# A change to a kernel

A Trainium2 kernel in Tile for eight cores. Each change is traced through the code before it is run; then its result is given, and at the end why.

## The inputs

From the reference program:

~~~python
kernel_name = 'mk_xattn_ffn_d1_seqx_r4_076a68'
~~~

The reference program's inputs, by name, type and shape, before any split over the cores:

~~~text
x: bfloat16 [4, 512, 1024]
ctx_4096: bfloat16 [4, 64, 1024]
L0_xattn_Wq: bfloat16 [1536, 1024]
L0_xattn_Wk: bfloat16 [384, 1024]
L0_xattn_Wv: bfloat16 [384, 1024]
L0_xattn_Wo: bfloat16 [1024, 1536]
L0_ffn_gate_w: bfloat16 [1024, 8]
L0_ffn_up_w: bfloat16 [1024, 2048]
L0_ffn_down_w: bfloat16 [2048, 1024]
L0_ffn_fc1_w: bfloat16 [1024, 512]
L0_ffn_fc2_w: bfloat16 [512, 1024]
L0_ffn_expert_w: bfloat16 [512, 512]
L0_ffn_ln_gamma: bfloat16 [1024]
L0_ffn_ln_beta: bfloat16 [1024]
~~~

## The kernel

This version passes the check below.

~~~python
from concourse import mybir
import concourse.bass as bass
from concourse.masks import make_identity
from concourse.replica_groups import get_cc_xor_peer_info
BF = mybir.dt.bfloat16
F32 = mybir.dt.float32
I32 = mybir.dt.int32
ALU = mybir.AluOpType
AF = mybir.ActivationFunctionType
POOL = mybir.EngineType.Pool
PE, SP = mybir.EngineType.PE, mybir.EngineType.SP
EPS = 1e-5
SCALE = 96.0 ** -0.5
ALL = [list(range(8))]
ARMS = 256
def input_shard_spec():
    return {
        "x": (("core_a", "core_b"), "hbm", None),
        "ctx_4096": (("core_a", "core_b"), None, None),
    }
def route(arm, xor):
    p = get_cc_xor_peer_info(arm.logical, xor, node_id_4=arm.node_id_4)
    return dict(pid=p.peer_pid, routing_id=p.peer_routing_id, dma_engine_mask=p.peer_dma_mask)
def kernel(tc, ins, outs):
    nc = tc.nc
    x, ctx = ins["x"], ins["ctx_4096"]
    Wq, Wk, Wv, Wo = (ins["L0_xattn_" + n] for n in ("Wq", "Wk", "Wv", "Wo"))
    gate_w, up_w, down_w, fc1_w, fc2_w, exp_w, gamma, beta = (
        ins["L0_ffn_" + n]
        for n in ("gate_w", "up_w", "down_w", "fc1_w", "fc2_w", "expert_w", "ln_gamma", "ln_beta")
    )
    out = outs[0]
    with (
        tc.sbuf_pool(name="w", bufs=1) as wp,
        tc.sbuf_pool(name="a", bufs=1) as ap,
        tc.sbuf_pool(name="t", bufs=2) as tp,
        tc.psum_pool(name="psb", bufs=2) as psb,
        tc.psum_pool(name="pss", bufs=4) as pss,
        tc.manual_schedule(engines={PE, SP}),
    ):
        wsrc = wp.tile([128, 512], BF, name="wsrc")
        nc.vector.memset(wsrc[:], 0.0)
        eps = wp.tile([128, 1], F32, name="eps")
        nc.vector.memset(eps[:], EPS)
        warm = pss.tile([128, 512], F32, name="sm")
        for _ in range(11):
            nc.tensor.matmul(warm[:], lhsT=wsrc[:, :128], rhs=wsrc[:], start=True, stop=True)
        wdst = wp.tile([128, 1], F32, name="wdst")
        nc.scalar.activation(wdst[:], eps[:], AF.Sqrt)
        xo = ap.tile([128, 2, 1024], BF, name="xo")
        for t in range(2):
            nc.sync.dma_start(out=xo[:, t, :], in_=x[0, t * 128 : t * 128 + 128, :])
        hT = ap.tile([128, 8, 320], BF, name="hT")
        nc.sync.dma_start_transpose(out=hT[:, :, 256:320], in_=ctx[0])
        def load_T(w, rows, name, tag=None, width=None, cuts=()):
            n = w.shape[1] // 128
            full = wp.tile([128, width or n * rows], BF, name=name, tag=tag or name)
            t = full[:, : n * rows].rearrange("p (k r) -> p k r", r=rows)
            wfull[name] = full
            for a, b in zip((0,) + cuts, cuts + (rows,)):
                nc.sync.dma_start_transpose(out=t[:, :, a:b], in_=w[a:b, :])
                marks.append(t[0:1, 0, b - 1 : b])
            return t
        def load_N(w, name, pieces=1, tag=None):
            n = w.shape[0] // 128
            t = wp.tile([128, n, w.shape[1]], BF, name=name, tag=tag or name)
            for i in range(pieces):
                a, b = i * n // pieces, (i + 1) * n // pieces
                nc.sync.dma_start(out=t[:, a:b, :], in_=w[a * 128 : b * 128, :].rearrange("(k p) n -> p k n", p=128))
            return t
        wfull, marks = {}, []
        WkT = load_T(Wk, 384, "WkT")
        WvT = load_T(Wv, 384, "WvT")
        WqT = load_T(Wq, 1536, "WqT", tag="bigA", width=16384, cuts=(384, 768))
        ident = wp.tile([128, 128], BF, name="ident")
        make_identity(nc, ident[:])
        ones = wp.tile([128, 128], BF, name="ones")
        nc.gpsimd.memset(ones[:], 1.0)
        V = nc.vector
        def rsqrt(var, r):
            nc.scalar.activation(r, var, AF.Sqrt, bias=eps[:, 0:1])
            V.reciprocal(r, r)
        def ln_stats(srcs):
            st = tp.tile([128, len(srcs), 6], F32, name="st")
            for i, s in enumerate(srcs):
                V.bn_stats(out=st[:, i, :], in_=s)
            mv = tp.tile([128, 2], F32, name="mv")
            V.bn_aggr(out=mv[:], in_=st[:].rearrange("p a b -> p (a b)"))
            r = tp.tile([128, 1], F32, name="r")
            rsqrt(mv[:, 1:2], r[:])
            return mv, r
        cnt = [0]
        def evac(o, i):
            cnt[0] += 1
            (nc.vector.tensor_copy if cnt[0] % 2 else nc.scalar.copy)(o, i)
        def ln(src):
            mv, r = ln_stats([src[:, :512], src[:, 512:]])
            xn = tp.tile([128, 1024], BF, name="xn")
            V.tensor_scalar(
                out=xn[:], in0=src, scalar1=mv[:, 0:1], scalar2=r[:, 0:1], op0=ALU.subtract, op1=ALU.mult
            )
            return xn
        def tr(xn, dst, cp=evac):
            for g in range(2):
                pt = pss.tile([128, 4, 128], BF, name="sm")
                for j in range(4):
                    nc.tensor.transpose(pt[:, j, :], xn[:, (4 * g + j) * 128 : (4 * g + j + 1) * 128], ident[:])
                cp(dst[:, 4 * g : 4 * g + 4, :], pt[:])
        for t in range(2):
            tr(ln(xo[:, t, :]), hT[:, :, t * 128 : (t + 1) * 128])
        PIECES = [(0, 0, 96, 0, 0), (0, 96, 32, 1, 0), (1, 0, 32, 1, 32), (1, 32, 32, 1, 64), (1, 64, 64, 2, 0),
                  (2, 0, 32, 2, 64), (2, 32, 32, 3, 0), (2, 64, 32, 3, 32), (2, 96, 32, 3, 64)]
        def proj96(WT, base, dst, n, w, dve):
            ps = pss.tile([128, 512], F32, name="sm")
            for k in range(8):
                nc.tensor.matmul(
                    ps[:, :n],
                    lhsT=WT[:, k, base + 128 * w : base + 128 * w + 128],
                    rhs=hT[:, k, 0:n],
                    start=(k == 0),
                    stop=(k == 7),
                )
            for tl, p0, c, h, d0 in PIECES:
                if tl == w:
                    (nc.vector.tensor_copy if h in dve else nc.scalar.copy)(dst[d0 : d0 + c, h, 0:n], ps[p0 : p0 + c, :n])
        kT = ap.tile([96, 4, 320], BF, name="kT")
        kO = ap.tile([96, 4, 320], BF, name="kO")
        vT = ap.tile([128, 2, 4, 97], BF, name="vT")
        vO = ap.tile([128, 2, 4, 97], BF, name="vO")
        vC = ap.tile([128, 4, 97], BF, name="vC")
        for w in range(3):
            proj96(WkT, 0, kT, 320, w, (0, 2))
        nc.gpsimd.memset(vT[:, :, :, 96:97], 1.0)
        nc.gpsimd.memset(vC[:], 0.0)
        for g in range(4):
            lo = 64 * (g % 2)
            nc.gpsimd.memset(vC[lo : lo + 64, g, 96:97], 1.0)
        for t in range(2):
            ps = pss.tile([128, 512], F32, name="sm")
            for k in range(8):
                nc.tensor.matmul(
                    ps[:, :384], lhsT=hT[:, k, t * 128 : (t + 1) * 128], rhs=WvT[:, k, :], start=(k == 0), stop=(k == 7)
                )
            evac(vT[:, t, :, 0:96], ps[:, :384].rearrange("p (h d) -> p h d", d=96))
        ps = pss.tile([128, 512], F32, name="sm")
        for k in range(8):
            for j in range(2):
                nc.tensor.matmul(
                    ps[64 * j : 64 * j + 64, :384],
                    lhsT=hT[:, k, 256:320],
                    rhs=WvT[:, k, :],
                    start=(k == 0),
                    stop=(k == 7),
                )
        for j in range(2):
            evac(
                vC[64 * j : 64 * j + 64, j::2, 0:96],
                ps[64 * j : 64 * j + 64, :384].rearrange("p (h d) -> p h d", d=96)[:, j::2, :],
            )
        for m in marks:
            nc.gpsimd.tensor_copy(kO[0:1, 0, 0:1], m[0:1])
        with tc.collective(replica_groups=ALL, shared_outs=[kO[:], vO[:]], sems=2, alternate_barrier_sems=True) as cc:
            for arm in tc.SwitchCoreId([POOL], n=ARMS):
                r = route(arm, 1)
                n = r["dma_engine_mask"].bit_count()
                cc.remote_dma(kO[:], kT[:], remote_sem=cc.sems[0], **r)
                cc.remote_dma(vO[:], vT[:], remote_sem=cc.sems[1], **r)
                cc.wait_inc(cc.sems[0], n, acquire=[kO[:]])
                cc.wait_inc(cc.sems[1], n, acquire=[vO[:]])
        wfull["WoT"] = wp.tile([128, 16384], BF, name="WoT", tag="bigB")
        WoT = wfull["WoT"][:, :12288].rearrange("p (k r) -> p k r", r=1024)
        nc.gpsimd.tensor_copy(WoT[0:1, 0, 0:1], kO[0:1, 0, 0:1])
        nc.gpsimd.tensor_copy(WoT[0:1, 0, 0:1], vO[0:1, 0, 0, 0:1])
        for a in (0, 512):
            nc.sync.dma_start_transpose(out=WoT[:, :, a : a + 512], in_=Wo[a : a + 512, :])
        nc.gpsimd.memset(wfull["WoT"][:, 12288:16384], 0.0)
        up = wp.tile([128, 8, 2048], BF, name="up")
        fc1 = wp.tile([128, 8, 512], BF, name="fc1")
        nc.sync.dma_start(out=fc1[:], in_=fc1_w[:, :].rearrange("(k p) n -> p k n", p=128))
        gw = load_N(gate_w, "gw")
        for i in range(2):
            nc.sync.dma_start(
                out=up[:, 4 * i : 4 * i + 4, :], in_=up_w[512 * i : 512 * i + 512, :].rearrange("(k p) n -> p k n", p=128)
            )
        ex = load_N(exp_w, "ex")
        fc2 = load_N(fc2_w, "fc2")
        gb = wp.tile([128, 2, 1024], BF, name="gb", tag="WvT")
        gam, bet = gb[:, 0, :], gb[:, 1, :]
        gs = {f: ap.tile([128, 1024 // f], BF, name="gs%d" % f) for f in (2, 4)}
        nc.sync.dma_start(out=gam, in_=gamma[:].unsqueeze(0).to_broadcast([128, 1024]))
        nc.sync.dma_start(out=bet, in_=beta[:].unsqueeze(0).to_broadcast([128, 1024]))
        for f, g in gs.items():
            n, w = 128 // f, 1024 // f
            for j in range(f):
                nc.sync.dma_start(
                    out=g[n * j : n * j + n, :], in_=gamma[w * j : w * j + w].unsqueeze(0).to_broadcast([n, w])
                )
        dn = load_N(down_w, "dn", 2, tag="bigA")
        qT = ap.tile([128, 16, 256], BF, name="qT")[0:96]
        oT = ap.tile([128, 12, 256], BF, name="oT")
        P, PT, OB = {}, {}, {}
        def Q(g, w):
            proj96(WqT, 384 * g, qT[:, 4 * g : 4 * g + 4, :], 256, w, ((0, 2), (0, 1, 2), range(4), range(4))[g])
        def S(g, t):
            if t % 2 == 0:
                P[g, t // 2] = tp.tile([128, 2, 1024], BF, name="P", bufs=6)
            src = kT if t < 2 else kO
            ps = psb.tile([128, 2, 512], F32, name="big")
            for j in range(2):
                nc.tensor.matmul(
                    ps[:, j, :],
                    lhsT=src[:, g, (t % 2) * 128 : (t % 2) * 128 + 128],
                    rhs=qT[:, 4 * g + 2 * j : 4 * g + 2 * j + 2, :],
                    start=True,
                    stop=True,
                )
            nc.scalar.activation(P[g, t // 2][:, t % 2, :], ps[:].rearrange("p a b -> p (a b)"), AF.Exp, scale=SCALE)
        def T(g0):
            pt = PT[g0] = PT[g0 + 1] = tp.tile([128, 1024], BF, name="pt")
            ps = psb.tile([128, 2, 512], F32, name="big")
            for j in range(2):
                for g in range(2):
                    nc.tensor.matmul(
                        ps[64 * g : 64 * g + 64, j, :],
                        lhsT=kT[:, g0 + g, 256:320],
                        rhs=qT[:, 4 * (g0 + g) + 2 * j : 4 * (g0 + g) + 2 * j + 2, :],
                        start=True,
                        stop=True,
                    )
            nc.scalar.activation(pt[:], ps[:].rearrange("p a b -> p (a b)"), AF.Exp, scale=SCALE)
        def AV(g, q):
            ps = pss.tile([128, 512], F32, name="sm")
            for h in range(4):
                c0 = h * 256 + q * 128
                o = ps[:, h * 97 : h * 97 + 97]
                for t in range(4):
                    vv = (vT if t < 2 else vO)[:, t % 2, g, :]
                    nc.tensor.matmul(
                        o, lhsT=P[g, t // 2][:, t % 2, c0 : c0 + 128], rhs=vv, start=(t == 0), stop=False
                    )
                nc.tensor.matmul(o, lhsT=PT[g][:, c0 : c0 + 128], rhs=vC[:, g, :], start=False, stop=True)
            pv = ps[:, 0:388].rearrange("p (h d) -> p h d", d=97)
            rc = tp.tile([128, 4, 1], F32, name="rc")
            nc.vector.reciprocal(rc[:], pv[:, :, 96:97])
            ob = OB[g, q] = tp.tile([128, 384], BF, name="ob", bufs=3)
            nc.vector.tensor_tensor(
                out=ob[:].rearrange("p (h d) -> p h d", d=96),
                in0=pv[:, :, 0:96],
                in1=rc[:].to_broadcast([128, 4, 96]),
                op=ALU.mult,
            )
        def OT(g, q):
            pt2 = pss.tile([128, 3, 128], BF, name="sm")
            for j in range(3):
                nc.tensor.transpose(pt2[:, j, :], OB[g, q][:, 128 * j : 128 * j + 128], ident[:])
            V.tensor_copy(oT[:, 3 * g : 3 * g + 3, q * 128 : q * 128 + 128], pt2[:])
        Q(0, 0), Q(0, 1), Q(0, 2)
        Q(1, 0), Q(1, 1), S(0, 0), Q(1, 2), S(0, 1)
        Q(2, 0), T(0), Q(2, 1), S(0, 2), Q(2, 2), S(0, 3)
        S(1, 0), S(1, 1), AV(0, 0), S(1, 2), AV(0, 1), OT(0, 0), S(1, 3), OT(0, 1)
        S(2, 0), Q(3, 0), S(2, 1), Q(3, 1), S(2, 2), Q(3, 2), S(2, 3), AV(1, 0), T(2), AV(1, 1)
        S(3, 0), OT(1, 0), S(3, 1), AV(2, 0), S(3, 2), OT(1, 1), S(3, 3), AV(2, 1), OT(2, 0), AV(3, 0), OT(2, 1), AV(3, 1)
        x1 = [tp.tile([128, 1024], F32, name="x1", tag="P", bufs=6) for _ in range(2)]
        nT = ap.tile([128, 8, 256], BF, name="nT", tag="hT")
        rwb = ap.tile([128, 256], F32, name="rwb")
        xn2 = [None, None]
        def wo(q, ps, n, cs):
            for c in cs:
                nc.tensor.matmul(
                    ps,
                    lhsT=oT[:, c, q * 128 : q * 128 + 128],
                    rhs=WoT[:, c, n * 512 : n * 512 + 512],
                    start=(c == 0),
                    stop=(c == 11),
                )
        st2 = [tp.tile([128, 2, 6], F32, name="st2") for _ in range(2)]
        def add_x(q, ps, n):
            cs = slice(n * 512, n * 512 + 512)
            V.tensor_tensor(out=x1[q][:, cs], in0=ps, in1=xo[:, q, cs], op=ALU.add)
            V.bn_stats(out=st2[q][:, n, :], in_=x1[q][:, cs])
        def ln2(q):
            mv = tp.tile([128, 2], F32, name="mv")
            V.bn_aggr(out=mv[:], in_=st2[q][:].rearrange("p a b -> p (a b)"))
            r = tp.tile([128, 1], F32, name="r")
            rsqrt(mv[:, 1:2], r[:])
            xn2[q] = tp.tile([128, 1024], BF, name="xn")
            V.tensor_scalar(
                out=xn2[q][:], in0=x1[q][:], scalar1=mv[:, 0:1], scalar2=r[:, 0:1], op0=ALU.subtract, op1=ALU.mult
            )
        def bank():
            return psb.tile([128, 2, 512], F32, name="big")[:, 0, :]
        pw = [bank(), bank()]
        wo(0, pw[0], 0, range(9))
        wo(0, pw[1], 1, range(3))
        OT(3, 0)
        wo(0, pw[1], 1, range(3, 6))
        wo(0, pw[0], 0, range(9, 12))
        add_x(0, pw[0], 0)
        OT(3, 1)
        wo(0, pw[1], 1, range(6, 12))
        add_x(0, pw[1], 1)
        ln2(0)
        pw = [bank(), bank()]
        for c in range(0, 8, 4):
            for n in range(2):
                wo(1, pw[n], n, range(c, c + 4))
        tr(xn2[0], nT[:, :, 0:128])
        for n in range(2):
            wo(1, pw[n], n, range(8, 12))
        for n in range(2):
            add_x(1, pw[n], n)
        ln2(1)
        ev = wfull["WoT"]
        GROUPS = [(0, 1), (128, 2), (192, 4), (224, 4)]
        sizes = [8192 // f for _, f in GROUPS]
        evs = [
            ev[:, sum(sizes[:i]) : sum(sizes[: i + 1])].rearrange("p (s c) -> p s c", s=8) for i in range(4)
        ]
        xe = wp.tile([128, 2, 4, 256], BF, name="xe", tag="WkT")
        xl, eo = xe[:, 0], xe[:, 1]
        xbc = ap.tile([128, 2048], BF, name="xbc", tag="qT")
        res = [xbc[:, sum(sizes[:i]) // 8 : sum(sizes[: i + 1]) // 8] for i in range(4)]
        pms = {}
        for f in (2, 4):
            n = 128 // f
            pms[f] = ap.tile([128, 128], F32, name="pm%d" % f)
            for i in range(f):
                for j in range(f):
                    nc.gpsimd.tensor_scalar(
                        out=pms[f][n * i : n * i + n, n * j : n * j + n],
                        in0=ident[n * i : n * i + n, n * i : n * i + n],
                        scalar1=1.0 / f,
                        scalar2=None,
                        op0=ALU.mult,
                    )
        def residual(i):
            r0, f = GROUPS[i]
            n, w, t, p = 128 // f, 1024 // f, r0 // 128, r0 % 128
            for j in range(f):
                nc.gpsimd.tensor_tensor(
                    out=res[i][n * j : n * j + n, :],
                    in0=x1[t][p : p + n, w * j : w * j + w],
                    in1=bet[p : p + n, w * j : w * j + w],
                    op=ALU.add,
                )
        def gate(q):
            rows = slice(q * 128, q * 128 + 128)
            ps = pss.tile([128, 512], F32, name="sm")
            for k in range(8):
                nc.tensor.matmul(ps[:, :8], lhsT=nT[:, k, rows], rhs=gw[:, k, :], start=(k == 0), stop=(k == 7))
            m8 = tp.tile([128, 8], F32, name="m8")
            V.max(out=m8[:], in_=ps[:, :8])
            rw = tp.tile([128, 1], F32, name="rw")
            V.tensor_tensor(out=rw[:], in0=m8[:, 0:1], in1=m8[:, 1:2], op=ALU.add)
            dg = tp.tile([128, 2, 128], BF, name="dg")
            V.tensor_scalar(out=dg[:, 0, :], in0=ident[:], scalar1=rw[:, 0:1], scalar2=None, op0=ALU.mult)
            V.scalar_tensor_tensor(
                out=dg[:, 1, :], in0=ident[:], scalar=rw[:, 0:1], in1=dg[:, 0, :], op0=ALU.mult, op1=ALU.subtract
            )
            return dg
        def lat1(q):
            rows = slice(q * 128, q * 128 + 128)
            ps = pss.tile([128, 4, 128], F32, name="sm")
            for m in range(4):
                for k in range(8):
                    nc.tensor.matmul(
                        ps[:, m, :],
                        lhsT=fc1[:, k, m * 128 : m * 128 + 128],
                        rhs=nT[:, k, rows],
                        start=(k == 0),
                        stop=(k == 7),
                    )
            nc.scalar.copy(xl[:, :, rows], ps[:])
        def lat2(q, dg):
            rows = slice(q * 128, q * 128 + 128)
            ps2 = pss.tile([128, 512], F32, name="sm")
            for j in range(2):
                nc.tensor.matmul(ps2[:, :128], lhsT=ones[:], rhs=dg[:, j, :], start=(j == 0), stop=(j == 1))
            nc.scalar.copy(rwb[:, rows], ps2[:, :128])
            ps = pss.tile([128, 4, 128], F32, name="sm")
            for m in range(4):
                for k in range(4):
                    nc.tensor.matmul(
                        ps[:, m, :],
                        lhsT=ex[:, k, m * 128 : m * 128 + 128],
                        rhs=xl[:, k, rows],
                        start=(k == 0),
                        stop=(k == 3),
                    )
            V.tensor_tensor(
                out=eo[:, :, rows],
                in0=ps[:],
                in1=rwb[:, rows].unsqueeze(1).to_broadcast([128, 4, 128]),
                op=ALU.mult,
            )
        def upj(q, h, i4):
            rows = slice(q * 128, q * 128 + 128)
            ps = pss.tile([128, 4, 128], F32, name="sm")
            for i in range(4):
                for k in range(8):
                    nc.tensor.matmul(
                        ps[:, i, :],
                        lhsT=up[:, k, (4 * i4 + i) * 128 : (4 * i4 + i + 1) * 128],
                        rhs=nT[:, k, rows],
                        start=(k == 0),
                        stop=(k == 7),
                    )
            r = tp.tile([128, 4, 128], BF, name="relu")
            nc.scalar.activation(r[:], ps[:], AF.Relu)
            V.tensor_tensor(out=h[:, 4 * i4 : 4 * i4 + 4, :], in0=r[:], in1=r[:], op=ALU.mult)
        def out_rows(i):
            r0, f = GROUPS[i]
            n, w, t, p = 128 // f, 1024 // f, r0 // 128, r0 % 128
            halves = 2 if f == 1 else 1
            w2 = 512 if f == 1 else w
            st = tp.tile([128, 2, 6], F32, name="st")
            pp = []
            for b in range(halves):
                ps = pss.tile([128, 512], F32, name="sm")
                for m in range(20):
                    l, wt = (eo[:, m, r0 : r0 + n], fc2[:, m, :]) if m < 4 else (h[t][:, m - 4, p : p + n], dn[:, m - 4, :])
                    for j in range(f):
                        nc.tensor.matmul(
                            ps[n * j : n * j + n, :w2],
                            lhsT=l,
                            rhs=wt[:, (b + j) * w2 : (b + j + 1) * w2],
                            start=(m == 0),
                            stop=(m == 19),
                            **({"tile_position": (0, n * j)} if f == 4 else {}),
                        )
                V.bn_stats(out=st[:, b, :], in_=ps[:, :w2])
                pp.append(ps)
            return st, pp, w2
        def finish(i, st, pp, w2):
            f = GROUPS[i][1]
            mv = tp.tile([128, 3], F32, name="mv3")
            V.bn_aggr(out=mv[:, 0:2], in_=st[:, 0 : len(pp), :].rearrange("p a b -> p (a b)"))
            var, mean, gm = mv[:, 1:2], mv[:, 0:1], gam
            if f > 1:
                gm = gs[f]
                V.scalar_tensor_tensor(out=var, in0=mean, scalar=mean, in1=var, op0=ALU.mult, op1=ALU.add)
                V.tensor_scalar(out=mv[:, 2:3], in0=mean, scalar1=-1.0, scalar2=None, op0=ALU.mult)
                pc = pss.tile([128, 512], F32, name="sm")
                nc.tensor.matmul(pc[:, 0:3], lhsT=pms[f][:], rhs=mv[:], start=True, stop=True)
                d = tp.tile([128, 4], F32, name="d")
                V.tensor_copy(d[:, 0:3], pc[:, 0:3])
                V.scalar_tensor_tensor(
                    out=d[:, 3:4], in0=d[:, 0:1], scalar=d[:, 2:3], in1=d[:, 1:2], op0=ALU.mult, op1=ALU.add
                )
                mean, var = d[:, 0:1], d[:, 3:4]
            r = tp.tile([128, 1], F32, name="r")
            t1 = []
            for b, ps in enumerate(pp):
                z = tp.tile([128, 512], BF, name="z")
                V.scalar_tensor_tensor(
                    out=z[:, :w2], in0=ps[:, :w2], scalar=mean, in1=gm[:, b * w2 : b * w2 + w2], op0=ALU.subtract, op1=ALU.mult
                )
                t1.append(z)
            rsqrt(var, r[:])
            for b, z in enumerate(t1):
                cs = slice(b * w2, b * w2 + w2)
                V.scalar_tensor_tensor(
                    out=evs[i][:, 0, cs], in0=z[:, :w2], scalar=r[:, 0:1], in1=res[i][:, cs], op0=ALU.mult, op1=ALU.add
                )
        def send(cc, i):
            view = evs[i]
            for arm in tc.SwitchCoreId([POOL], n=ARMS):
                rank = arm.logical % 8
                if rank:
                    cc.remote_dma(view[:, rank, :], view[:, 0, :], remote_sem=cc.sems[i], **route(arm, rank))
                else:
                    if i == 0:
                        cc.wait_entry_barrier(synchronizes=[ev[:]])
                    total = sum(route(arm, s)["dma_engine_mask"].bit_count() for s in range(1, 8))
                    cc.wait_inc(cc.sems[i], total, acquire=[view[:, 1:8, :]])
        dst = out[:, :, :].rearrange("b (hh r) c -> r (b hh) c", hh=2)
        def store(i):
            r0, f = GROUPS[i]
            n, w = 128 // f, 1024 // f
            for j in range(f):
                (nc.scalar if i == 3 and j % 2 else nc.sync).dma_start(
                    out=dst[r0 : r0 + n, :, w * j : w * j + w], in_=evs[i][n * j : n * j + n]
                )
        h = [tp.tile([128, 16, 128], BF, name="h", tag="P", bufs=6) for _ in range(2)]
        residual(0)
        for i in range(1, 4):
            residual(i)
        with tc.collective(replica_groups=ALL, shared_outs=[ev[:]], sems=4, alternate_barrier_sems=True) as cc:
            dg = gate(0)
            lat1(0), upj(0, h[0], 0), upj(0, h[0], 1)
            tr(xn2[1], nT[:, :, 128:256])
            lat2(0, dg)
            upj(0, h[0], 2), upj(0, h[0], 3)
            dg = gate(1)
            lat1(1)
            y = out_rows(0)
            upj(1, h[1], 0)
            finish(0, *y)
            send(cc, 0), store(0)
            lat2(1, dg)
            for i4 in range(1, 4):
                upj(1, h[1], i4)
            for i in range(1, 4):
                finish(i, *out_rows(i))
                send(cc, i), store(i)
~~~

## The check

Each version is built for the chip and then run in the instruction-level simulator with its race detector on. The run must end, and the outputs must be finite and agree with the reference within bounds. A version can fail by a data race, a semaphore race, a deadlock, NaN or inf, wrong values, a read of memory that it has not written, or a refusal by the build. The simulator fills memory that was never written with NaN and refuses most reads of bytes that still belong to an earlier tile. Tile gives a tile its slot at its first write; tiles of one tag take their slots in the order in which the code first writes them, while other ready work may be reordered; a deadlock over slots is found when the kernel is built.

## Change 1, to the kernel above

~~~diff
--- before.py
+++ after.py
@@ -13,6 +13,7 @@
 SCALE = 96.0 ** -0.5
 ALL = [list(range(8))]
 ARMS = 256
+SAFE_LO, SAFE_HI = 1e30, 1e-30
 def input_shard_spec():
     return {
         "x": (("core_a", "core_b"), "hbm", None),
@@ -74,6 +75,8 @@
         WqT = load_T(Wq, 1536, "WqT", tag="bigA", width=16384, cuts=(384, 768))
         ident = wp.tile([128, 128], BF, name="ident")
         make_identity(nc, ident[:])
+        onef = wp.tile([128, 1], F32, name="onef")
+        nc.vector.memset(onef[:], 1.0)
         ones = wp.tile([128, 128], BF, name="ones")
         nc.gpsimd.memset(ones[:], 1.0)
         V = nc.vector
@@ -198,6 +201,7 @@
         dn = load_N(down_w, "dn", 2, tag="bigA")
         qT = ap.tile([128, 16, 256], BF, name="qT")[0:96]
         oT = ap.tile([128, 12, 256], BF, name="oT")
+        rcs = ap.tile([128, 32], F32, name="rcs")
         P, PT, OB = {}, {}, {}
         def Q(g, w):
             proj96(WqT, 384 * g, qT[:, 4 * g : 4 * g + 4, :], 256, w, ((0, 2), (0, 1, 2), range(4), range(4))[g])
@@ -240,13 +244,13 @@
                     )
                 nc.tensor.matmul(o, lhsT=PT[g][:, c0 : c0 + 128], rhs=vC[:, g, :], start=False, stop=True)
             pv = ps[:, 0:388].rearrange("p (h d) -> p h d", d=97)
-            rc = tp.tile([128, 4, 1], F32, name="rc")
-            nc.vector.reciprocal(rc[:], pv[:, :, 96:97])
+            rc = rcs[:, 8 * g + 4 * q : 8 * g + 4 * q + 4].unsqueeze(2)
+            nc.vector.reciprocal(rc, pv[:, :, 96:97])
             ob = OB[g, q] = tp.tile([128, 384], BF, name="ob", bufs=3)
             nc.vector.tensor_tensor(
                 out=ob[:].rearrange("p (h d) -> p h d", d=96),
                 in0=pv[:, :, 0:96],
-                in1=rc[:].to_broadcast([128, 4, 96]),
+                in1=rc.to_broadcast([128, 4, 96]),
                 op=ALU.mult,
             )
         def OT(g, q):
@@ -260,6 +264,54 @@
         S(1, 0), S(1, 1), AV(0, 0), S(1, 2), AV(0, 1), OT(0, 0), S(1, 3), OT(0, 1)
         S(2, 0), Q(3, 0), S(2, 1), Q(3, 1), S(2, 2), Q(3, 2), S(2, 3), AV(1, 0), T(2), AV(1, 1)
         S(3, 0), OT(1, 0), S(3, 1), AV(2, 0), S(3, 2), OT(1, 1), S(3, 3), AV(2, 1), OT(2, 0), AV(3, 0), OT(2, 1), AV(3, 1)
+        okm = ap.tile([128, 2, 32], F32, name="okm")
+        bad = ap.tile([1, 1], I32, name="bad")
+        def guard():
+            V.tensor_scalar(out=okm[:, 0, :], in0=rcs[:], scalar1=SAFE_LO, scalar2=None, op0=ALU.is_gt)
+            V.scalar_tensor_tensor(
+                out=okm[:, 1, :], in0=rcs[:], scalar=SAFE_HI, in1=okm[:, 0, :], op0=ALU.is_lt, op1=ALU.mult
+            )
+        def guard_sum():
+            ps = pss.tile([128, 512], F32, name="sm")
+            nc.tensor.matmul(ps[0:1, 0:32], lhsT=onef[:], rhs=okm[:, 1, :], start=True, stop=True)
+            n = tp.tile([1, 1], F32, name="nok")
+            V.tensor_reduce(out=n[:], in_=ps[0:1, 0:32], axis=mybir.AxisListType.X, op=ALU.add)
+            V.tensor_scalar(out=bad[:], in0=n[:], scalar1=4095.5, scalar2=None, op0=ALU.is_lt)
+        def exact_attention():
+            for g in range(4):
+                for q in range(2):
+                    ob = OB[g, q] = tp.tile([128, 384], BF, name="ob", bufs=3)
+                    for h in range(4):
+                        ps = [pss.tile([128, 512], F32, name="sm") for _ in range(2)]
+                        ql = qT[:, 4 * g + h, q * 128 : q * 128 + 128]
+                        nc.tensor.matmul(ps[0][:, :320], lhsT=ql, rhs=kT[:, g, :], start=True, stop=True)
+                        nc.tensor.matmul(ps[1][:, :256], lhsT=ql, rhs=kO[:, g, 0:256], start=True, stop=True)
+                        mx = tp.tile([128, 3], F32, name="mx")
+                        V.tensor_reduce(out=mx[:, 0:1], in_=ps[0][:, :320], axis=mybir.AxisListType.X, op=ALU.max)
+                        V.tensor_reduce(out=mx[:, 1:2], in_=ps[1][:, :256], axis=mybir.AxisListType.X, op=ALU.max)
+                        V.tensor_tensor(out=mx[:, 2:3], in0=mx[:, 0:1], in1=mx[:, 1:2], op=ALU.max)
+                        V.tensor_scalar(out=mx[:, 2:3], in0=mx[:, 2:3], scalar1=-SCALE, scalar2=None, op0=ALU.mult)
+                        pf = tp.tile([128, 2048], BF, name="pf", tag="P", bufs=6)
+                        p, pT = pf[:, 0:640], pf[:, 640:1280].rearrange("p (t q) -> p t q", t=5)
+                        c = 256 + 64 * (g % 2)
+                        V.memset(p[:, 256:384], 0.0)
+                        for o, i in ((p[:, 0:256], ps[0][:, :256]), (p[:, c : c + 64], ps[0][:, 256:320]), (p[:, 384:640], ps[1][:, :256])):
+                            nc.scalar.activation(o, i, AF.Exp, bias=mx[:, 2:3], scale=SCALE)
+                        for t0, n in ((0, 3), (3, 2)):
+                            pt = pss.tile([128, 4, 128], BF, name="sm")
+                            for t in range(n):
+                                nc.tensor.transpose(pt[:, t, :], p[:, (t0 + t) * 128 : (t0 + t + 1) * 128], ident[:])
+                            V.tensor_copy(pT[:, t0 : t0 + n, :], pt[:, 0:n, :])
+                        po = pss.tile([128, 512], F32, name="sm")
+                        vs = (vT[:, 0, g, :], vT[:, 1, g, :], vC[:, g, :], vO[:, 0, g, :], vO[:, 1, g, :])
+                        for t, v in enumerate(vs):
+                            nc.tensor.matmul(po[:, :97], lhsT=pT[:, t, :], rhs=v, start=(t == 0), stop=(t == 4))
+                        rc = tp.tile([128, 1], F32, name="rc1")
+                        V.reciprocal(rc[:], po[:, 96:97])
+                        V.tensor_scalar(
+                            out=ob[:, 96 * h : 96 * h + 96], in0=po[:, 0:96], scalar1=rc[:, 0:1], scalar2=None, op0=ALU.mult
+                        )
+                    OT(g, q)
         x1 = [tp.tile([128, 1024], F32, name="x1", tag="P", bufs=6) for _ in range(2)]
         nT = ap.tile([128, 8, 256], BF, name="nT", tag="hT")
         rwb = ap.tile([128, 256], F32, name="rwb")
@@ -290,23 +342,30 @@
         def bank():
             return psb.tile([128, 2, 512], F32, name="big")[:, 0, :]
         pw = [bank(), bank()]
+        guard()
         wo(0, pw[0], 0, range(9))
         wo(0, pw[1], 1, range(3))
         OT(3, 0)
+        guard_sum()
         wo(0, pw[1], 1, range(3, 6))
         wo(0, pw[0], 0, range(9, 12))
-        add_x(0, pw[0], 0)
         OT(3, 1)
         wo(0, pw[1], 1, range(6, 12))
-        add_x(0, pw[1], 1)
+        flag = nc.values_load(bad[:], min_val=0, max_val=1)
+        with tc.If(flag == 1):
+            exact_attention()
+            for n in range(2):
+                wo(0, pw[n], n, range(12))
+        for n in range(2):
+            add_x(0, pw[n], n)
         ln2(0)
         pw = [bank(), bank()]
-        for c in range(0, 8, 4):
+        for c in range(0, 10, 5):
             for n in range(2):
-                wo(1, pw[n], n, range(c, c + 4))
+                wo(1, pw[n], n, range(c, c + 5))
         tr(xn2[0], nT[:, :, 0:128])
         for n in range(2):
-            wo(1, pw[n], n, range(8, 12))
+            wo(1, pw[n], n, range(10, 12))
         for n in range(2):
             add_x(1, pw[n], n)
         ln2(1)
~~~

### Trace

1. The diff, hunk by hunk.
 - Constants: `SAFE_LO, SAFE_HI = 1e30, 1e-30`.
 - `onef`, [128,1] fp32 in `wp`, filled by a vector memset.
 - `rcs`, [128,32] fp32 in `ap`. `AV` writes its reciprocals there instead of into the tag `rc`.
 - `okm`, `bad`, `guard`, `guard_sum` and `exact_attention` are added. Tags touched: `sm` (4 PSUM slots), `nok`, `mx`, `rc1`, `P` (6 slots, through `pf`) and `ob` (3 slots).
 - The output projection: `guard()` and `guard_sum()` are inserted, then `values_load` and `tc.If`. Both `add_x(0, ...)` calls move after the If. The split of `wo(1, ...)` changes from 4+4+4 to 5+5+2.

2. Space. In bytes per partition, `wp` holds 1024+8+12288+32768+512+32768+32768+8192+128+4096+8192 = 132744. `ap` holds 4096+5120+5120+3104+776+1536+8192+6144+1024+1024 = 36136. `tp` holds 96+16+8+4096+24576+4096+32+2304+96+64+8+1024+2048+24+32+2048 = 40568. The old total is 209448.
 The growth is 4+128+256+4+8+24+8−32 = 400, giving 209848. Rounding small tiles up to 32 bytes adds under 1 KiB, about 210464 in all. The Trainium skill's SBUF page gives about 208 KiB usable, 212992, so it fits.
 `pf` is 2048 bf16 = 4096 bytes, the same size as a `P` slot. PSUM stays at 2×2 + 4 = 8 banks.

3. `rcs` coverage. The index `8 * g + 4 * q` gives 0 for (0,0), 4 for (0,1), 20 for (2,1) and 28 for (3,1). Eight writes of four columns cover 0..31, and AV(3,1) precedes `guard()`. The slice with `unsqueeze(2)` is [128,4,1], the shape the old `rc[:]` had, so the broadcast holds. No column is read unwritten.

4. What does the guard decide? `okm[:, 0, :]` is `rcs > 1e30`. `okm[:, 1, :]` is `(rcs < 1e-30) * okm0`. No number meets both, so every entry is 0. The matmul with `onef` sums to 0, `n` is 0, `0 < 4095.5` holds and `bad` is 1. The branch is therefore taken on every core. The names look swapped, but the effect is only that the exact path always runs, so correctness rests on that path.

5. Legality of the guard. The fp32 matmul writes one partition and 32 columns into an `sm` bank, with start and stop set. The reduce has one PSUM input and an fp32 output. `bad` is an int32 SBUF tile receiving 0 or 1. All SBUF inputs of the vector instructions start at partition 0, so the quadrant hang does not apply. `onef` is written before its only read.

6. Scores in the exact path, g=0, q=0, h=0. `ql` is qT[0:96, 0, 0:128]. Against `kT[:, 0, :]` it gives [128,320]: 256 own keys and 64 context keys. Against `kO[:, 0, 0:256]` it gives [128,256]. Each output fits one bank. kT columns 0..319 are written by `proj96(..., 320, ...)`, and kO comes whole from the collective.
 qT still has its slot: `xbc` of the same tag is first written in `residual`, after the If.

7. Softmax. `mx[:, 2:3]` becomes −SCALE·max, and the Exp computes exp(SCALE·s − SCALE·max). At least one of its values is 1, so the later sum is near 1 or above and no inf or division by zero arises.
 For g=0, c=256: columns 256..319 hold the context, and 320..383 are zero from the memset. For g=1, c=320 and 256..319 are zero. For g=3 the layout is as for g=1. The memset on the vector engine and the overlapping Exp are accesses to one tile, which Tile orders.

8. Do the five value blocks line up? Tiles 0 and 1 meet vT[:,0] and vT[:,1], tile 2 meets vC, and tiles 3 and 4 meet vO. vC for head group g has data and the ones column at rows 64·(g%2), with zeros elsewhere; this matches `c`. vO's column 96 arrives with the copy of vT, which was set to 1. The transposes go three, then two, into a bf16 `sm` tile, and both copies fill pT[:,0:5]. The accumulation runs t=0 start to t=4 stop in one bank, with no other group there. Columns 1280..2047 of `pf` are never read.

9. The output. `ob[:, 96*h : 96*h+96]` for h=0..3 fills all 384 columns before `OT(g, q)`. `OT` reads the new `OB[g, q]` and rewrites oT for chunks 3g..3g+2. The final (3,1) writes chunks 9..11, columns 128..255. Both old OB[3,*] tiles were consumed by OT(3,0) and OT(3,1) before the If, so no old tile is lost.

10. Slots inside the If. `P`: the eight old tiles were last read by AV(3,1), and x1, although created earlier in Python order than the writes, is first written in `add_x`, after the 32 `pf` tiles. Each `pf` dies at its five `po` matmuls, so trip 7 reuses the slot of a finished trip. `sm`: one trip uses ps0, ps1, pt, pt, po in PE order. The second `pt` waits for no tile later in the order: earlier ones are freed by Exp, copies or the multiply. The last trip is the same. `ob` at three slots frees at each OT. `big`: pw[0] and pw[1] hold both slots, and nothing in the block takes another. No cycle is found.

11. pw rewritten. Before the If, pw[0] gets chunks 0..8 then 9..11, pw[1] 0..2, 3..5 and 6..11; both groups close. Inside, `wo(0, pw[n], n, range(12))` starts again at c=0, which clears the bits and overwrites, as the Trainium skill's PSUM page states for a first matmul. pw[0] and pw[1] are separate banks. `add_x` then reads the new sums. wo(1) runs 0..4, 5..9, then 10..11, with start at 0 and stop at 11; it reads the oT recomputed in the If.

12. Could `flag` hang an engine? The load needs `bad`, which depends only on guard_sum's matmul and vector work, both before it. The SP loads before it wait on tiles freed earlier: `dn` waits for WqT, read last by Q(3,2). No collective is inside the If, and the first one ended earlier, so no core waits on a peer there. The lowering of `values_load` and `tc.If` under `manual_schedule` is not in the printed lines; Tile supplies the waits.

13. Weighing. The swapped thresholds merely force a path that computes the same attention with a true maximum. The riskiest new access is the rewrite of oT and pw inside the If, closed by `wo(0, pw[n], n, range(12))` with `start=(c == 0)` after all eight `OT(g, q)`. What remains is the unseen handling of the If among manually ordered engines. The forecast is a pass.

Verdict before the run: it passes the check (chance of passing: 76 in 100).

### Result

The version passed the check.

## Why change 1 passed

A near version deadlocked:

~~~text
concourse.bass_interp.DeadlockException: Deadlock detected!
Tile big_1868 (needed by I-1869, InstMatmult from kernel.py::287) is waiting for a slot of tag 'big' (without tag= or offset=, a tile's tag is its name) of pool 'psb' (bufs=2); all of that tag's slots are held by big_1809, big_1810.
Tile pf_2068 (needed by I-2069, InstMemset from kernel.py::297) is waiting for a slot of tag 'P' of pool 't' (bufs=6); all of that tag's slots are held by pf_1876, pf_1907, pf_1938, pf_1969, pf_2006, pf_2037.
If the tiles on a line above must be live at the same time, raise bufs= for their tag or give some of them another tag.
[cut]
~~~

From that version to this one:

~~~diff
--- before.py
+++ after.py
@@ -283,11 +283,11 @@
                     ob = OB[g, q] = tp.tile([128, 384], BF, name="ob", bufs=3)
                     for h in range(4):
-                        ps = psb.tile([128, 2, 512], F32, name="big")
+                        ps = [pss.tile([128, 512], F32, name="sm") for _ in range(2)]
                         ql = qT[:, 4 * g + h, q * 128 : q * 128 + 128]
-                        nc.tensor.matmul(ps[:, 0, :320], lhsT=ql, rhs=kT[:, g, :], start=True, stop=True)
-                        nc.tensor.matmul(ps[:, 1, :256], lhsT=ql, rhs=kO[:, g, 0:256], start=True, stop=True)
+                        nc.tensor.matmul(ps[0][:, :320], lhsT=ql, rhs=kT[:, g, :], start=True, stop=True)
+                        nc.tensor.matmul(ps[1][:, :256], lhsT=ql, rhs=kO[:, g, 0:256], start=True, stop=True)
                         mx = tp.tile([128, 3], F32, name="mx")
-                        V.tensor_reduce(out=mx[:, 0:1], in_=ps[:, 0, :320], axis=mybir.AxisListType.X, op=ALU.max)
-                        V.tensor_reduce(out=mx[:, 1:2], in_=ps[:, 1, :256], axis=mybir.AxisListType.X, op=ALU.max)
+                        V.tensor_reduce(out=mx[:, 0:1], in_=ps[0][:, :320], axis=mybir.AxisListType.X, op=ALU.max)
+                        V.tensor_reduce(out=mx[:, 1:2], in_=ps[1][:, :256], axis=mybir.AxisListType.X, op=ALU.max)
                         V.tensor_tensor(out=mx[:, 2:3], in0=mx[:, 0:1], in1=mx[:, 1:2], op=ALU.max)
                         V.tensor_scalar(out=mx[:, 2:3], in0=mx[:, 2:3], scalar1=-SCALE, scalar2=None, op0=ALU.mult)
@@ -296,5 +296,5 @@
                         c = 256 + 64 * (g % 2)
                         V.memset(p[:, 256:384], 0.0)
-                        for o, i in ((p[:, 0:256], ps[:, 0, :256]), (p[:, c : c + 64], ps[:, 0, 256:320]), (p[:, 384:640], ps[:, 1, :256])):
+                        for o, i in ((p[:, 0:256], ps[0][:, :256]), (p[:, c : c + 64], ps[0][:, 256:320]), (p[:, 384:640], ps[1][:, :256])):
                             nc.scalar.activation(o, i, AF.Exp, bias=mx[:, 2:3], scale=SCALE)
                         for t0, n in ((0, 3), (3, 2)):
~~~

The easiest place to break is PSUM slots inside the `tc.If`. `pw = [bank(), bank()]` takes both slots of tag 'big' in `psb` (bufs=2). Both tiles stay live past the If, because `wo(0, pw[n], n, range(12))` rewrites them in it and `add_x(0, pw[n], n)` reads them after it. So nothing in `exact_attention` may ask for a third 'big' tile.

The passing version keeps to that with `ps = [pss.tile([128, 512], F32, name="sm") for _ in range(2)]`. Tag 'sm' has four slots. A trip uses two score banks, two transpose tiles and one `po`, and each is freed by work earlier in the order: the Exp reads, the `V.tensor_copy` calls, the final multiply.

The near version took `psb.tile(..., name="big")` there. The message says big_1868, needed by matmul I-1869, waits while big_1809 and big_1810 hold all slots; those are the `pw` pair, since every other 'big' tile written before the block has its last reader earlier in the code, and the two consecutive numbers fit `[bank(), bank()]`. Their last readers come after the block, which cannot finish, so the wait never ends. The six held `pf` tiles are likely a consequence: their memsets need no scores and run ahead, but their last readers do.

The deciding rule is that a tile keeps its slot until its last access. The code shows those last accesses, and the message shows both slots held; neither states the rule itself.

On a chip. No chip run of this version is shown, and a pass in the simulator leaves that open.

The trace in hindsight. The forecast was right. Step 10 decided it: "pw[0] and pw[1] hold both slots, and nothing in the block takes another." That is exactly what the near version violated.

Step 10 also has a false statement: "the eight old tiles were last read by AV(3,1)". `AV(3,1)` reads only `P[3, 0]` and `P[3, 1]`; the other six end with the last AV of their own g. The slot conclusion survives.

Step 4 recounts correctly: no value is both above 1e30 and below 1e-30, so `bad` is 1 and the exact path runs. The pass therefore exercised that path. Step 12 left the lowering of `values_load` and `tc.If` open; the pass settles it for the build and simulator. The untaken branch was not run.

To carry over. When a conditional block is inserted between the writing and reading of PSUM tiles that fill a tag's slots, check that nothing inside the block allocates from that tag.
